# A change to a kernel

A Trainium2 kernel in raw Bass. Each change is traced through the code before it is run; then its result is given, and at the end why.

## The inputs

From the reference program:

~~~python
kernel_name = 'mk_gnn_resnorm_d4_gnn_r32_b4bd69'
~~~

The reference program's inputs, by name, type and shape:

~~~text
x: float32 [50000, 128]
src: int32 [50000]
dst: int32 [50000]
edge_attr_128: float32 [50000, 128]
edge_weight1: float32 [50000, 1]
L0_gnn_W: float32 [128, 128]
L0_gnn_b: float32 [128]
L0_gnn_ln_gamma: float32 [128]
L0_gnn_ln_beta: float32 [128]
L1_gnn_ln_in_g: float32 [128]
L1_gnn_ln_in_b: float32 [128]
L1_gnn_Wq: float32 [3, 128, 256]
L1_gnn_bq: float32 [3, 256]
L1_gnn_Wk: float32 [3, 128, 256]
L1_gnn_bk: float32 [3, 256]
L1_gnn_Wv: float32 [3, 128, 256]
L1_gnn_bv: float32 [3, 256]
L1_gnn_We: float32 [3, 1, 256]
L1_gnn_Wskip: float32 [3, 128, 128]
L1_gnn_bskip: float32 [3, 128]
L1_gnn_ln_g: float32 [3, 128]
L1_gnn_ln_b: float32 [3, 128]
L2_gnn_adj_norm_sp: float32 [1]
L2_gnn_W_l: float32 [128, 128]
L2_gnn_b_l: float32 [128]
L2_gnn_W_r: float32 [128, 128]
L2_gnn_gamma: float32 [128]
L2_gnn_beta: float32 [128]
L3_gnn_Wq: float32 [128, 128]
L3_gnn_bq: float32 [128]
L3_gnn_Wk: float32 [128, 128]
L3_gnn_bk: float32 [128]
L3_gnn_Wv: float32 [128, 128]
L3_gnn_bv: float32 [128]
L3_gnn_We: float32 [128, 128]
L3_gnn_Wskip: float32 [128, 128]
L3_gnn_bskip: float32 [128]
L3_gnn_Wbeta: float32 [384, 1]
L3_gnn_ln_gamma: float32 [128]
L3_gnn_ln_beta: float32 [128]
~~~

## The kernel

This version passes the check below. Parts that the changes do not touch are left out, as marked.

~~~python
from contextlib import ExitStack
import math
import concourse.bass as bass
import concourse.mybir as mybir
import numpy as np
F32 = mybir.dt.float32
BF16 = mybir.dt.bfloat16
F16 = mybir.dt.float16
I32 = mybir.dt.int32
ALU = mybir.AluOpType
ACT = mybir.ActivationFunctionType
AX = mybir.AxisListType
P = 128
D = 128
J = 7
U = 4
SCORE, SHARE = 2, 1
EAHEAD = 5
JN = 7
UB = 8
RING = 4
LEAD, DRAIN = 5, 3
AHEAD = 4
GROUPS = [(0, 4), (4, 7)]
NG = len(GROUPS)
FAR = float(1 << 20)
SMALL = 2.0 ** -70
LOW = -1.0e30
EPS = 1.0e-5
SRC, PLACE, SAME, END, WGT, NODE, OWN1, OWN2, MEAN, REAL = range(10)
FIELDS = 10
def padded(n):
    return -(-n // (P * JN * UB)) * P * JN * UB
def turns(eng, n, body, cut=None):
    cut = 1 if cut is None else min(cut, n - 1)
    body(0)
    if cut > 1:
        with eng.Fori(1, cut) as t:
            body(t)
    for t in range(max(cut, 1), n):
        body(t)
def wait(eng, sem, value, passed=None):
    if isinstance(value, int) and value <= 0:
        return
    eng.wait_ge(sem, value)
    if passed is not None and not isinstance(value, int):
        eng.sem_inc(passed, 1)
class Chain:
    def __init__(self, eng, sem, per=0):
        self.eng, self.sem, self.per, self.base, self.n = eng, sem, per, 0, 0
    def at(self, chunk):
        self.base, self.n = chunk * self.per, 0
    def __call__(self, ins):
        self.n += 1
        ins.then_inc(self.sem, 1)
        self.eng.wait_ge(self.sem, self.base + self.n)
    def end(self):
        assert self.n == self.per, (self.n, self.per)
class Span:
# ... lines 60 to 65 stand in the diff
    def __init__(self, nc, args, outs):
        self.nc = nc
        self.a = args
        self.out = outs
        self.NR = args["x"].shape[0]
        self.COLS = self.NR // P
        self.NB = self.COLS // J
# ... lines 73 to 79 stand in the diff
        handle = self.nc.alloc_semaphore(self.name(what))
        self.sems.append(handle)
        return handle
    def end_phase(self):
        self.nc.clear_and_free_semaphores(self.sems)
        self.nc.all_engine_barrier()
        self.sems = []
    def name(self, what):
        self.names += 1
        return f"{what}_{self.names}"
def rows(table, j=JN):
    n = table.shape[0] // P * P
    return table[0:n].rearrange("(p b j) d -> p b (j d)", p=P, j=j)
def wide(col, n):
    return col.to_broadcast([P, n])
class Chunk:
    def __init__(self, k, t, u, lag=0):
        self.t, self.u = t, u + lag
        self.n = t * UB + self.u
        self.there = not isinstance(t, int) or 0 <= self.n < k.NB
    def slot(self, ring):
        return self.u % ring
    def count(self, per, more):
        return self.n * per + more
    def use(self, ring):
        return self.t * (UB // ring) + self.u // ring
def column(k, t, u, lag, j):
    return Chunk(k, t, u, lag + j // J), j % J
class Steps:
    def __init__(self, eng, sem, passed, shared=False):
        self.passed = passed
        self.eng, self.sem, self.shared, self.per, self.chunk, self.n = eng, sem, shared, None, None, 0
    def at(self, chunk):
        if not self.shared and self.per is not None:
            self.eng.sem_inc(self.passed, 1)
            self.eng.sem_clear(self.sem)
        self.chunk, self.n = chunk, 0
    def put(self, *steps):
        steps[-1].then_inc(self.sem, 1)
        self.n += 1
    def land(self):
        wait(self.eng, self.sem, self.chunk.count(self.per, self.n) if self.shared and self.per is not None else self.n)
    def __call__(self, *independent):
        self.put(*independent)
        self.land()
    def before_form_without_wait(self, passed):
        if self.shared and not isinstance(self.chunk.t, int):
            self.eng.sem_inc(passed, 1)
    def end(self):
        assert self.per in (None, self.n)
        self.per = self.n
class Order:
    def __init__(self, eng, sems, passed):
        self.eng, self.sems, self.passed = eng, sems, passed
        self.count, self.now = [0] * len(sems), 0
    def begin(self, turn):
        self.now = turn % len(self.sems)
        if self.count[self.now]:
            self.eng.wait_ge(self.sems[self.now], self.count[self.now])
            self.eng.sem_inc(self.passed, 1)
            self.eng.sem_clear(self.sems[self.now])
        self.count[self.now] = 0
    def put(self, ins):
        ins.then_inc(self.sems[self.now], 1)
        self.count[self.now] += 1
        return self.now, self.count[self.now]
    def land(self, mark):
        self.eng.wait_ge(self.sems[mark[0]], mark[1])
def walk(k, eng, one, lead, drain, cut=None):
# ... lines 149 to 153 left out
    turns(eng, k.TN, body, cut)
    for u in range(UB, UB + drain):
        one(k.TN - 1, u)
# ... lines 157 to 248 left out
def setup(k):
    nc, A = k.nc, k.a
    NB, COLS, T = k.NB, k.COLS, k.T
    early = k.early
    with ExitStack() as c:
        sb = lambda n, s, d=F32: c.enter_context(nc.sbuf_tensor(k.name(n), s, d))
        ps = lambda n: c.enter_context(nc.psum_tensor(k.name(n), [P, 512], F32))
        sem = lambda n: k.semaphore(n)
# ... lines 257 to 260 left out
        a0, a1, count, before = cols("a0"), cols("a1"), cols("count"), cols("before")
# ... lines 262 to 265 left out
        info = sb("info", [P, COLS, 2], I32)
# ... lines 267 to 282 left out
        table = sb("table", [P, COLS])
# ... lines 284 to 300 left out
        with nc.Block(no_gpsimd_drain=True) as b:
            @b.sync
            def _(sp):
# ... lines 304 to 306 left out
                sp.dma_start(src_i[:], flat(A["src"])).then_inc(loaded, 16)
                sp.dma_start(w_in[:], A["weight"].rearrange("(p c) o -> p (c o)", p=P)).then_inc(loaded, 16)
                src = A["src"].rearrange("(p b j) -> p b j", p=P, j=J)
                def one(t, u):
                    if isinstance(t, int) and t == 0 and u == UB - 1:
                        with nc.allow_non_contiguous_dma(reason="columns of gains"):
                            for tile, ap in k.raw.loads:
                                sp.dma_start(tile, ap).then_inc(raw_in, 16)
                    ch = Chunk(early, t, u, EAHEAD)
                    if ch.there:
                        wait(sp, got_in[ch.slot(UB)], ch.use(UB) * 16 * J)
                        sp.dma_start(idx[:, ch.slot(UB), :], src[:, ch.n, :]).then_inc(idx_in[ch.slot(UB)], 16)
                    ch = Chunk(early, t, u)
                    if ch.there:
                        wait(sp, got_in[ch.slot(UB)], (ch.use(UB) + 1) * 16 * J)
                        sp.dma_start(rows(k.xsrc)[:, ch.n, :], got[:, ch.slot(UB)].rearrange("p j d -> p (j d)")).then_inc(put_out[ch.slot(UB)], 16)
                walk(early, sp, one, EAHEAD, 0)
                sp.wait_ge(raw_in, 16 * len(k.raw.loads))
                sp.wait_ge(made, 1)
                sp.dma_start(k.meta.rearrange("p b f j -> p (b f j)"),
                             rec[:].rearrange("p b f j -> p (b f j)")).then_inc(stored, 16)
                sp.dma_start(k.info.rearrange("(p c) f -> p (c f)", p=P), info[:].rearrange("p c f -> p (c f)")).then_inc(stored, 16)
                sp.dma_start(k.share.rearrange("(p c) f -> p (c f)", p=P), share[:]).then_inc(stored, 16)
                sp.dma_start(k.inner.rearrange("p b j -> p (b j)"), inner[:]).then_inc(stored, 16)
                sp.wait_ge(stored, 64)
                for u in range(UB):
                    sp.wait_ge(put_out[u], early.TN * 16)
            @b.gpsimd
            def _(pool):
                pool.memset(k.ident[:], 0.0).then_inc(pooled, 1)
                pool.memset(k.ones[:], 1.0).then_inc(pooled, 1)
                pool.memset(k.ones_bf[:], 1.0).then_inc(pooled, 1)
                pool.memset(k.root[:], -0.5).then_inc(pooled, 1)
                pool.memset(k.eps[:, 0:1], PieceNorm.LN_SCALE * EPS).then_inc(pooled, 1)
                pool.memset(k.eps[:, 1:2], PieceNorm.LN_SCALE * EPS / 4).then_inc(pooled, 1)
                pool.memset(upper[:], 1.0).then_inc(pooled, 1)
                pool.memset(lower[:], 1.0).then_inc(pooled, 1)
                pool.wait_ge(pooled, 8)
                pool.iota(slot_i[:], pattern=[[1, COLS]], base=0, channel_multiplier=COLS).then_inc(consts, 1)
                pool.affine_select(out=k.ident[:], in_=k.ident[:], compare_op=ALU.not_equal, fill=1.0, base=0,
                                   pattern=[[-1, P]], channel_multiplier=1).then_inc(consts, 1)
                pool.affine_select(out=upper[:], in_=upper[:], compare_op=ALU.is_gt, fill=0.0, base=0,
                                   pattern=[[1, P]], channel_multiplier=-1).then_inc(consts, 1)
                pool.affine_select(out=lower[:], in_=lower[:], compare_op=ALU.is_gt, fill=0.0, base=0,
                                   pattern=[[-1, P]], channel_multiplier=1).then_inc(consts, 1)
                pool.iota(iota_i[:], pattern=[[1, max(COLS, P)]], base=0, channel_multiplier=0).then_inc(consts, 1)
                def one(t, u):
                    ch, i = Chunk(early, t, u), u % UB
                    wait(pool, idx_in[i], (ch.use(UB) + 1) * 16, passed)
                    wait(pool, put_out[i], ch.use(UB) * 16, passed)
                    for j in range(J):
                        pool.indirect_dma_start(got[:, i, j, :], None, A["x"],
                                                bass.IndirectOffsetOnAxis(ap=idx[:, i, j : j + 1], axis=0)).then_inc(got_in[i], 16)
# ... lines 360 to 365 stand in the diff
                    ins = act.activation(end_t[0:n, i, :], part_ps[0:n, i * P : (i + 1) * P], ACT.Copy)
                ins.then_inc(end_copied, 1)
                act.wait_ge(end_copied, 1)
                for i in range(END_BLOCKS):
                    a, z = i * END_COLS, min((i + 1) * END_COLS, COLS)
                    for s in range(3):
                        act.dma_start(k.end_rows[a:z, s, :], end_t[0 : z - a, i, :]).then_inc(end_out, 16)
                act.wait_ge(rooting, 1)
                act.activation(guess[:], rad[:], ACT.Ln).then_inc(rooted, 1)
                act.wait_ge(rooted, 1)
                act.activation(guess[:], guess[:], ACT.Exp, scale=-0.5).then_inc(rooted, 1)
                act.wait_ge(end_out, 16 * 3 * END_BLOCKS)
            @b.vector
            def _(dve):
                step = Chain(dve, done)
                dve.wait_ge(loaded, 80)
                step(dve.tensor_copy(dst[:], dst_i[:]))
                step(dve.tensor_copy(nxt[:], nxt_i[:]))
                step(dve.tensor_copy(prv[:], prv_i[:]))
                step(dve.tensor_tensor(end[:], dst[:], nxt[:], ALU.not_equal))
                dve.nop().then_inc(ended, 1)
                step(dve.tensor_tensor(tmp[:], dst[:], prv[:], ALU.is_equal))
                step(dve.memset(tmp[:, 0:1], 0.0))
                step(dve.tensor_copy(field(recf, SAME), col(tmp)))
                step(dve.tensor_copy(field(recf, END), col(end)))
                step(dve.tensor_copy(field(rec, SRC), col(src_i)))
                step(dve.tensor_copy(field(recf, WGT), col(w_in)))
                step(dve.tensor_copy(k.head_node[:], dst_i[:, 0:1]))
                dve.wait_ge(consts, 5)
                step(dve.tensor_copy(k.spread[:], k.ident[:]))
                step(dve.memset(k.spread[0:1, 0:1], 0.0))
                step(dve.memset(k.spread[0:1, 1:P], -1.0))
                step(dve.tensor_copy(slot[:], slot_i[:]))
                step(dve.tensor_copy(iota[:], iota_i[:]))
                step(dve.tensor_copy(iota_h[:], iota[:]))
                step(dve.tensor_tensor(upto[:], slot[:], end[:], ALU.mult))
                step(dve.tensor_scalar(tmp[:], end[:], -FAR, FAR, ALU.mult, ALU.add))
                step(dve.tensor_tensor(a0[:], upto[:], tmp[:], ALU.add))
                v, o = a0, a1
                for b_ in range(k.BITS):
                    s = 1 << b_
                    step(dve.tensor_tensor(o[:, 0 : COLS - s], v[:, 0 : COLS - s], v[:, s:COLS], ALU.min))
                    step(dve.tensor_copy(o[:, COLS - s : COLS], v[:, COLS - s : COLS]))
                    v, o = o, v
                later = v
                step(dve.scalar_tensor_tensor(tmp[:], end[:], -1.0, upto[:], ALU.add, ALU.add))
                step(dve.memset(lo[:], 0.0))
                step(dve.tensor_tensor_scan(before[:], lo[:], tmp[:], -1.0, ALU.add, ALU.max))
                step(dve.tensor_scalar(head[:], dst[:], dst[:, 0:1], None, ALU.is_equal))
                step(dve.tensor_tensor(head[:], head[:], end[:], ALU.mult))
                step(dve.tensor_reduce(any_end[:], head[:], AX.X, ALU.add))
                step(dve.tensor_tensor(tmp[:], head[:], slot[:], ALU.mult))
# ... lines 418 to 514 left out
                step(dve.tensor_copy(table[:], table_ps[:, 0:COLS]))
# ... lines 516 to 522 left out
                step(dve.tensor_copy(info[:, :, 0], tmp[:]))
# ... lines 524 to 526 left out
                step(dve.tensor_copy(table[:], table_ps[:, 0:COLS]))
# ... lines 528 to 543 left out
                step(dve.tensor_copy(info[:].bitcast(F32)[:, :, 1], guess[:, 1, :]))
# ... lines 545 to 554 left out
            def _(pe):
# ... lines 556 to 572 left out
                def body(t):
                    for u in range(U):
                        blk = t * U + u
                        chunk(blk, u, isinstance(blk, int) and blk == 0, isinstance(blk, int) and blk == NB - 1)
# ... lines 577 to 587 left out
                for n, (give, take) in enumerate(((ends, alone), (alone, ends))):
# ... lines 589 to 592 left out
                    pe.matmul(part_ps[:, 0:COLS], take.hot_t[:, 0, :], table[:], start=True, stop=True)
                    pe.matmul(part2_ps[:, 0:COLS], take.hot_t[:, 1, :], table[:], start=True, stop=True).then_inc(told, 1)
class LogNorm:
    SETS = 1
    def __init__(self, k, c, i):
# ... lines 598 to 606 left out
        self.passed = k.semaphore(f"passed{i}")
        self.radicand, self.logged = k.semaphore(f"radicand{i}"), k.semaphore(f"logged{i}")
        self.guessed = k.semaphore(f"guessed{i}")
        self.rooted, self.applied = k.semaphore(f"rooted{i}"), k.semaphore(f"applied{i}")
# ... lines 611 to 650 left out
class PieceNorm:
    LN_SCALE = 2.0 ** (2.0 / 3.0)
    LIFT = 1.5 * 2.0 ** (1.0 / 3.0)
    def __init__(self, k, c, i, halved=False):
# ... lines 655 to 662 left out
        self.radicand, self.logged = k.semaphore(f"radicand{i}"), k.semaphore(f"logged{i}")
        self.guessed = k.semaphore(f"guessed{i}")
        self.rooted, self.applied = k.semaphore(f"rooted{i}"), k.semaphore(f"applied{i}")
# ... lines 666 to 705 left out
class LogNormTwice(LogNorm):
    SETS = 2
    def __init__(self, k, c, i):
        super().__init__(k, c, i)
        self.applied2 = k.semaphore("applied2")
# ... lines 711 to 715 left out
class Norm:
    def __init__(self, k, c, i):
# ... lines 718 to 723 left out
        self.passed = k.semaphore(f"passed{i}")
        self.radicand, self.powed = k.semaphore(f"radicand{i}"), k.semaphore(f"powed{i}")
        self.rooted, self.applied = k.semaphore(f"rooted{i}"), k.semaphore(f"applied{i}")
# ... lines 727 to 748 left out
class Flow:
    def __init__(self, k, c, n_in, n_out, n_src, fields=True):
        nc = self.nc = k.nc
        self.k, self.c = k, c
        sem = lambda n: k.semaphore(n)
# ... lines 754 to 789 left out
    def run(self, ins, gathers, outs, srcs, weights, dve_stages, act_stages, pool_stages, prep=False, pe_stages=(), sp_stages=(),
            begin=None, sp_end=None, sp_begin=None, pe_begin=None, sp_after=None, fetch=None, bring=None, cut=None):
# ... lines 792 to 800 left out
        with nc.Block(no_gpsimd_drain=True) as b:
            @b.sync
            def _(sp):
                def one(t, u):
                    c = chunk(t, u, LEAD)
                    if c.there:
# ... lines 807 to 812 left out
                        for tile, table in ins:
                            sp.dma_start(tile[:, c.slot(UB)].rearrange("p j d -> p (j d)"),
                                         rows(table)[:, c.n, :]).then_inc(self.loaded[c.slot(UB)], 16)
                    run_stages(sp, sp_stages, t, u)
                    if sp_after and isinstance(t, int) and t == 0 and u in sp_after:
                        sp_after[u](sp)
                    c = chunk(t, u, -DRAIN)
                    if c.there:
                        wait(sp, self.finished, c.count(1, 1), self.passed)
                        for i, table in enumerate(outs):
                            sp.dma_start(rows(table)[:, c.n, :],
# ... lines 824 to 826 left out
                walk(k, sp, one, LEAD, DRAIN, cut)
# ... lines 828 to 832 left out
            def _(pe):
# ... lines 834 to 869 left out
                walk(k, pe, one, LEAD, DRAIN, cut)
            @b.scalar
            def _(act):
# ... lines 873 to 899 left out
                walk(k, act, one, LEAD, DRAIN, cut)
            @b.gpsimd
            def _(pool):
                def gather(pool, c):
                    i = c.slot(UB)
                    wait(pool, self.rec_in[i], (c.use(UB) + 1) * 16, self.passed)
                    for j in range(J):
                        for tile, table, f in gathers:
                            pool.indirect_dma_start(tile[:, i, j, :], None, table,
                                                    bass.IndirectOffsetOnAxis(ap=self.rec[:, i, f, j : j + 1], axis=0)).then_inc(self.got[i], 16)
                stages = ([(AHEAD, fetch or gather)] if fetch or gathers else []) + list(pool_stages)
                walk(k, pool, lambda t, u: run_stages(pool, stages, t, u), LEAD, DRAIN, cut)
            @b.vector
            def _(dve):
                if begin:
                    begin(dve)
                steps = [Steps(dve, k.semaphore(f"done{i}"), self.passed) for i in range(len(dve_stages))]
# ... lines 917 to 923 left out
                walk(k, dve, one, LEAD, DRAIN, cut)
class RowNorm:
    def __init__(self, k, c, i, halved=False):
# ... lines 927 to 930 left out
        self.asked, self.rooted = k.semaphore(f"row_asked{i}"), k.semaphore(f"row_rooted{i}")
# ... lines 932 to 949 left out
        A = k.a
# ... lines 951 to 981 left out
class Prepare:
    def __init__(self, k, c, banks, rooms):
# ... lines 984 to 990 left out
        sem = lambda n: k.semaphore(n)
# ... lines 992 to 1084 left out
            step(dve.tensor_copy(self.sage_b[:, r, :], self.sage_b[:, 0, :]))
        dve.wait_ge(self.turned, 1)
        step(dve.tensor_copy(self.sage[:], self.sets[1][0][:, 0 : 2 * D]))
        dve.nop().then_inc(self.prepared, 1)
    def gates(self, dve, step):
        k, raw, tmp = self.k, self.k.raw, self.tmp
        wb, b4, full = raw.angle_gate, raw.angle_b, self.full
        heads = lambda ap, w: ap.rearrange("p (h w) -> p h w", h=H_A, w=w)
        kv, ee, _, own = angle_parts(raw.angle)
        step(dve.tensor_tensor(wb[:, 0, :], wb[:, 0, :], wb[:, 2, :], ALU.add))
        step(dve.tensor_tensor(wb[:, 1, :], wb[:, 1, :], wb[:, 2, :], ALU.subtract))
        def with_gate(out, v, n):
            step(dve.tensor_copy(out[:, :, 0:W_A], heads(v, W_A)))
            step(dve.tensor_tensor(tmp[0:n], v, wb[0:n, 0, :], ALU.mult))
            step(dve.tensor_reduce(out[:, :, W_A:V_A], heads(tmp[0:n], W_A), AX.X, ALU.add))
        with_gate(heads(kv[:, D:], V_A), raw.angle_v[:, 0, :], P)
        with_gate(heads(ee[:, D:], V_A), raw.angle_v[:, 1, :], P)
        step(dve.tensor_tensor(tmp[:], own[:, 0:D], wb[:, 1, :], ALU.mult))
        step(dve.tensor_reduce(own[:, D : D + 1], tmp[:], AX.X, ALU.add))
        step(dve.tensor_copy(full[:, 0 : 2 * D], b4[:, 0:2, :].rearrange("p s d -> p (s d)")))
        with_gate(heads(full[:, 2 * D :], V_A), b4[:, 2, :], 3)
        split_in_three(step, dve, full, self.rest_a, self.parts_a, self.angle_b[:, 0:QKV], k.ident)
        step(dve.tensor_copy(full[:, 0:D], b4[:, 3, :]))
        step(dve.tensor_tensor(tmp[0:3], b4[:, 3, :], wb[0:3, 1, :], ALU.mult))
        step(dve.tensor_reduce(full[:, D : D + 1], tmp[0:3], AX.X, ALU.add))
        part = slice(0, D + 1)
        split_in_three(step, dve, full[:, part], self.rest_a[:, part], self.parts_a[:, :, part], self.angle_b[:, QKV:], k.ident)
    def bring(self, sp):
        A = self.k.a
        for l, b in enumerate(self.rows):
            for i, n in enumerate(("bq", "bk", "bv")):
                sp.dma_start(b[:, 2 * i * D : 2 * (i + 1) * D], A["L1_gnn_" + n][l].unsqueeze(0)).then_inc(self.rows_in, 16)
            sp.dma_start(b[:, 6 * D : 8 * D], A["L1_gnn_We"][l]).then_inc(self.rows_in, 16)
            sp.dma_start(b[:, 8 * D : 9 * D], A["L1_gnn_bskip"][l].unsqueeze(0)).then_inc(self.rows_in, 16)
    def put_away(self, sp):
        k = self.k
        sp.wait_ge(self.prepared, 1)
        pairs = [(k.conv_w[l], self.w[:, l, :]) for l in range(k.L)] + [(k.conv_b[l], self.b[:, l, :]) for l in range(k.L)]
        pairs += [(k.sage_w, self.sage[:]), (k.sage_b, self.sage_b[:].rearrange("p r d -> p (r d)")),
                  (k.angle_w, k.raw.angle[:]), (k.angle_b, self.angle_b[:])]
        for table, tile in pairs:
            sp.dma_start(table, tile).then_inc(self.saved, 16)
        sp.wait_ge(self.saved, 16 * len(pairs))
CONV_W = 2 * X1 + 4 * D
def gcn(k):
    nc, A = k.nc, k.a
    bc = lambda n: A[n].partition_broadcast(P)
    with ExitStack() as c:
        sb = lambda n, s, d=F32: c.enter_context(nc.sbuf_tensor(k.name(n), s, d))
        sem = lambda n: k.semaphore(n)
        n = Flow(k, c, 1, 2, 1)
        first, second = LogNorm(k, c, 0), LogNormTwice(k, c, 1)
# ... lines 1137 to 1143 stand in the diff
        src_out = [sem(f"src_out{u}") for u in range(UB)]
# ... lines 1145 to 1164 stand in the diff
                pool.indirect_dma_start(own[:, i, j, :], None, A["x"], mine).then_inc(n.got[i], 16)
                if plain(c):
                    pool.indirect_dma_start(where[:, i, j, :], None, k.info.bitcast(F32), source).then_inc(n.got[i], 16)
                else:
                    pool.indirect_dma_start(both[:, i, j, :], None, k.x_info, source).then_inc(n.got[i], 16)
        def weigh(act, c):
            i = c.slot(UB)
            if plain(c):
                act.wait_ge(xs_in[i], (c.use(UB) + 1) * 16)
            n.wait_got(act, c)
            n.wait_rec(act, c)
            wait(act, edged, c.count(1, 2 - RING))
            wait(act, put_out[c.slot(RING)], c.use(RING) * 16)
            wait(act, n.turned, c.count(NG, (1 - RING) * NG))
            for j in range(J):
                act.activation(R(run, c)[:, j, :], xs[:, i, j, :], ACT.Copy, scale=where[:, i, j, 1:2])
                ins = act.activation(R(summed, c)[:, j, :], own[:, i, j, :], ACT.Copy, scale=n.field(c, OWN2)[:, j : j + 1])
            ins.then_inc(weighted, 1)
        def edges(dve, step, c):
            r = c.slot(RING)
            dve.wait_ge(weighted, c.count(1, 1))
            for j in range(J):
                prev = run[:, r, j - 1, :] if j else run[:, (r - 1) % RING, J - 1, :]
                step(dve.scalar_tensor_tensor(run[:, r, j, :], prev, n.field(c, SAME)[:, j : j + 1], run[:, r, j, :], ALU.mult, ALU.add))
            dve.nop().then_inc(edged, 1)
            step(*[dve.scalar_tensor_tensor(summed[:, r, j, :], run[:, r, j, :], n.field(c, OWN1)[:, j : j + 1], summed[:, r, j, :],
                                            ALU.mult, ALU.add) for j in range(J)])
            dve.nop().then_inc(n.prepped, 1)
        def keep(sp, c):
            wait(sp, edged, c.count(1, 1), n.passed)
            sp.dma_start(rows(k.runs)[:, c.n, :], R(run, c).rearrange("p j d -> p (j d)")).then_inc(put_out[c.slot(RING)], 16)
            with nc.allow_non_contiguous_dma(reason="one of two words"):
                sp.dma_start(k.meta[:, c.n, SRC, :], where[:, c.slot(UB), :, 0].bitcast(I32)).then_inc(src_out[c.slot(UB)], 16)
        def kept(sp):
            for u in range(RING):
                sp.wait_ge(put_out[u], k.NB // RING * 16)
            for u in range(UB):
                sp.wait_ge(src_out[u], k.TN * 16)
        def stats(dve, step, c):
            n.wait_z(dve, c)
            first.stats(dve, step, c, R(n.z, c))
        def residual(dve, step, c):
            v = R(y, c)
            dve.wait_ge(first.applied, c.count(1, 1))
            step(dve.tensor_tensor(v, v, every(k.ln_g), ALU.mult))
            step(dve.tensor_tensor(v, v, every(k.ln_b), ALU.add))
            step(dve.scalar_tensor_tensor(v, v, 0.0, own[:, c.slot(UB)], ALU.max, ALU.add))
            second.stats(dve, step, c, v)
        def apply_second(act, c):
            n.wait_stored(act, c)
            act.wait_ge(src_out[c.slot(UB)], (c.use(UB) + 1) * 16)
            second.apply(act, c, R(y, c), R(n.o[0], c))
            second.apply_twice(act, c, R(y, c), R(n.o[1], c))
        side = Prepare(k, c, [n.p_t[0][0], n.p_t[1][0], *n.p_m], [y, n.z, n.o[0]])
        def begin(dve):
            side.vector(dve)
            step = Chain(dve, begun)
            step(dve.memset(run[:, RING - 1, J - 1, :], 0.0))
            step(dve.memset(n.o[1][:, :, :, 0:1], 1.0))
# ... lines 1224 to 1230 stand in the diff
              [], prep=True, sp_stages=[(1, keep)], begin=begin, sp_end=kept,
              pe_begin=side.tensor, sp_after={-4: side.bring, UB - 1: side.put_away}, fetch=fetch, bring=bring, cut=cut)
        head, mine, hint, o, ot, z = [sb(x, s) for x, s in (("head", [P, D]), ("mine", [P, D]), ("hint", [P, 2]), ("o", [P, D]),
                                                             ("ot", [P, D]), ("z1", [P, D]))]
        norms = [RowNorm(k, c, i) for i in range(3)]
        cleared, fetched, joined, done, summed1 = [sem(x) for x in ("cleared", "fetched", "joined", "jdone", "summed1")]
        turned1, copied1, made1, ready, put = [sem(x) for x in ("turned1", "copied1", "made1", "ready", "put")]
        p_j, p_t, p_z = n.p_t[0][0], n.p_t[1][0], n.p_m[0]
        dinv = hint[:, 1:2]
        with nc.Block(no_gpsimd_drain=True) as b:
            @b.gpsimd
            def _(pool):
                pool.memset(head[:], 0.0).then_inc(cleared, 1)
                pool.wait_ge(cleared, 1)
                pool.indirect_dma_start(head[:], None, k.runs, bass.IndirectOffsetOnAxis(ap=k.join_row[:], axis=0),
                                        bounds_check=k.NR - 1, oob_is_err=False).then_inc(fetched, 16)
                pool.indirect_dma_start(mine[:], None, A["x"], bass.IndirectOffsetOnAxis(ap=k.head_node[:], axis=0)).then_inc(fetched, 16)
                pool.indirect_dma_start(hint[:].bitcast(I32), None, k.info, bass.IndirectOffsetOnAxis(ap=k.head_node[:], axis=0)).then_inc(fetched, 16)
                for norm in norms:
                    norm.root(pool)
                pool.wait_ge(ready, 1)
                for table, tile in ((k.res, z), (k.tab[1], o)):
                    pool.indirect_dma_start(table, bass.IndirectOffsetOnAxis(ap=k.join_row[:], axis=0), tile[:], None,
                                            bounds_check=k.NR - 1, oob_is_err=False).then_inc(put, 16)
                pool.wait_ge(put, 32)
            @b.tensor
            def _(pe):
                pe.matmul(p_j[:, 0:D], k.join_t[:], run[:, RING - 1, J - 1, :], start=True, stop=True).then_inc(joined, 1)
                pe.wait_ge(summed1, 1)
                pe.transpose(p_t[:, 0:D], o[:], k.ident[:]).then_inc(turned1, 1)
                pe.matmul(p_z[:, 0:D], k.ones_bf[:], k.b_rows[:, 0, :], start=True, stop=False)
                pe.wait_ge(copied1, 1)
                pe.matmul(p_z[:, 0:D], ot[:], k.w_skip[:], start=False, stop=True).then_inc(made1, 1)
            @b.scalar
            def _(act):
                act.wait_ge(turned1, 1)
                act.activation(ot[:], p_t[:, 0:D], ACT.Copy).then_inc(copied1, 1)
            @b.vector
            def _(dve):
                step = Chain(dve, done)
                dve.wait_ge(fetched, 48)
                step(dve.tensor_scalar(o[:], mine[:], dinv, None, ALU.mult))
                dve.wait_ge(joined, 1)
                step(dve.tensor_tensor(o[:], o[:], p_j[:, 0:D], ALU.add))
                step(dve.tensor_tensor(o[:], o[:], head[:], ALU.add))
                step(dve.tensor_scalar(o[:], o[:], dinv, None, ALU.mult))
                dve.nop().then_inc(summed1, 1)
                dve.wait_ge(made1, 1)
                norms[0].run(dve, step, p_z[:, 0:D], z[:])
                step(dve.tensor_tensor(z[:], z[:], k.ln_g[:], ALU.mult))
                step(dve.tensor_tensor(z[:], z[:], k.ln_b[:], ALU.add))
                step(dve.scalar_tensor_tensor(z[:], z[:], 0.0, mine[:], ALU.max, ALU.add))
# ... lines 1283 to 1289 left out
        self.A = sb("cA", [P, 2, H, J + 1])
# ... lines 1291 to 1354 left out
        sem(x) for x in ("rowed", "exped", "exp_in", "turned", "weighed", "untangled", "msummed", "mdone")]
# ... lines 1356 to 1412 left out
def conv(k, l, table, out):
# ... lines 1414 to 1417 left out
    with ExitStack() as c:
        tile = lambda n, s, d=F32: c.enter_context(nc.sbuf_tensor(k.name(n), s, d))
        sem = lambda n: k.semaphore(n)
# ... lines 1421 to 1499 left out
        of = mt
# ... lines 1501 to 1507 left out
        with nc.Block(no_gpsimd_drain=True) as b:
            @b.sync
            def _(sp):
# ... lines 1511 to 1514 left out
                def one(t, u):
# ... lines 1516 to 1523 left out
                    if c.there:
# ... lines 1525 to 1528 left out
                        for a, z_ in ((0, 2), (3, 6)):
                            sp.dma_start(xd[:, c.slot(UB), a:z_, :].rearrange("p j d -> p (j d)"),
                                         rows(table)[:, c.n, a * D : z_ * D]).then_inc(xd_in[c.slot(UB)], 16)
                    c = Chunk(k, t, u, 2)
                    if c.there:
                        wait(sp, turned, c.count(J, 1 + J), passed)
                        sp.dma_start(flat(own[:, c.slot(2)]), rows(table)[:, c.n, :]).then_inc(own_in[c.slot(2)], 16)
# ... lines 1536 to 1554 left out
            def _(pool):
                def one(t, u):
# ... lines 1557 to 1559 left out
                    for j in range(J):
# ... lines 1561 to 1565 left out
                        if shift and j == 6:
                            if isinstance(t, int) and t == 0 and u == 0:
# ... lines 1568 to 1570 left out
                        pool.indirect_dma_start(xs[:, i, j, 0:D], None, table,
                                                bass.IndirectOffsetOnAxis(ap=rec[:, i, SRC, j : j + 1], axis=0)).then_inc(got_in[i], 16)
                        if j in targets:
                            pool.indirect_dma_start(xd[:, i, j, :], None, table,
# ... lines 1575 to 1585 left out
                pool.indirect_dma_start(mine[:], None, table, row, bounds_check=k.NR - 1, oob_is_err=False).then_inc(fetched, 16)
# ... lines 1587 to 1740 left out
            def _(dve):
# ... lines 1742 to 1824 left out
                def one(t, u):
                    ahead, mid, c, c1, c2, c3, c4, c5 = [Chunk(k, t, u, lag) for lag in (SCORE, SHARE, 0, -1, -2, -3, -4, -5)]
                    early = Chunk(k, t, u, SCORE + 1)
# ... lines 1828 to 1830 left out
                    for j in range(J):
                        if mid.there and j in (0, 1, 4, 5, 6):
                            level(co.FIRST[j], mid)
                        if early.there and j in (2, 3, 4):
                            fill(j - 2, early)
# ... lines 1836 to 1892 left out
def sage(k):
    nc, A = k.nc, k.a
    table, out = k.tab[0], k.tab[1]
    with ExitStack() as c:
        sb = lambda n, s, d=F32: c.enter_context(nc.sbuf_tensor(k.name(n), s, d))
        sem = lambda n: k.semaphore(n)
# ... lines 1899 to 1964 left out
        def sums(pe, c):
            pe.wait_ge(both, c.count(1, 1))
            first = isinstance(c.n, int) and c.n == 0
            final = isinstance(c.n, int) and c.n == k.NB - 1
# ... lines 1969 to 1977 left out
        n.run([(own, table)], [(xs, table, SRC)], [out], lambda c: [R(mean, c), own[:, c.slot(UB)]], [wt[:, 0, :], wt[:, 1, :]],
# ... lines 1979 to 1991 left out
        with nc.Block(no_gpsimd_drain=True) as b:
            @b.gpsimd
            def _(pool):
# ... lines 1995 to 1999 left out
                pool.indirect_dma_start(mine[:], None, table, at_row, bounds_check=k.NR - 1, oob_is_err=False).then_inc(fetched, 16)
# ... lines 2001 to 2077 left out
def batch_norm(k):
    nc = k.nc
    with ExitStack() as c:
        sb = lambda n, s, d=F32: c.enter_context(nc.sbuf_tensor(k.name(n), s, d))
        sem = lambda n: k.semaphore(n)
# ... lines 2083 to 2098 left out
        block = lambda table, c: rows(table)[:, k.NB - 1 - c.n, :]
# ... lines 2100 to 2102 left out
        with nc.Block(no_gpsimd_drain=True) as b:
            @b.sync
            def _(sp):
                def one(t, u):
                    c = Chunk(k, t, u, LEAD)
# ... lines 2108 to 2120 left out
                walk(k, sp, one, LEAD, 2, 1)
# ... lines 2122 to 2173 left out
            def _(pool):
                last = bass.IndirectOffsetOnAxis(ap=k.last_place[:], axis=0)
                for i, table in enumerate((k.tab[1], k.tab[0])):
                    pool.indirect_dma_start(far[:, i, :], None, table, last).then_inc(far_in, 16)
# ... lines 2178 to 2218 left out
def angle(k):
    nc, A = k.nc, k.a
    H, W, V = H_A, W_A, V_A
    table = k.res
    with ExitStack() as c:
        sb = lambda n, s, d=F32: c.enter_context(nc.sbuf_tensor(k.name(n), s, d))
        sem = lambda n: k.semaphore(n)
# ... lines 2226 to 2264 left out
        with nc.Block(no_gpsimd_drain=True) as b:
            @b.sync
            def _(sp):
                def one(t, u):
# ... lines 2269 to 2274 left out
                    if c.there:
# ... lines 2276 to 2279 left out
                        sp.dma_start(flat(own[:, c.slot(UB)]), rows(table)[:, c.n, :]).then_inc(own_in[c.slot(UB)], 16)
# ... lines 2281 to 2291 left out
                for u in range(UB):
                    sp.wait_ge(kept[u], k.TN * 16)
            @b.gpsimd
            def _(pool):
                def one(t, u):
# ... lines 2297 to 2304 left out
                    for j in range(J):
                        if c.there:
                            wait(pool, turned, c.count(J, j + 1 - 2 * J), passed)
                            pool.indirect_dma_start(xs[:, r, j, :], None, table,
# ... lines 2309 to 2572 left out
        mt, zf, mf, of, gf = sb("mt", [P, D]), sb("zf", [P, D + 1]), sb("mf", [P, D]), sb("of", [P, D]), sb("gf", [P, 2])
        cleared, fetched = sem("cleared"), sem("fetched")
        with nc.Block(no_gpsimd_drain=True) as b:
            @b.gpsimd
            def _(pool):
# ... lines 2578 to 2582 left out
                pool.indirect_dma_start(mine[:], None, table, row, bounds_check=k.NR - 1, oob_is_err=False).then_inc(fetched, 16)
# ... lines 2584 to 2590 left out
            @b.scalar
            def _(act):
                merge[1](act)
            @b.vector
            def _(dve):
                merge[2](dve)
        f_turned, f_copied, f_made, f_out, f_low, f_exp, f_put, f_done = [
            sem(n) for n in ("f_turned", "f_copied", "f_made", "f_out", "f_low", "f_exp", "f_put", "f_done")]
        norms = [RowNorm(k, c, 0), RowNorm(k, c, 1, halved=True)]
        with nc.Block(no_gpsimd_drain=True) as b:
            @b.tensor
            def _(pe):
                pe.transpose(p_t[0][:, 0:D], mine[:], k.ident[:]).then_inc(f_turned, 1)
                pe.matmul(p_o[0][:, 0 : D + 1], k.ones_bf[:], b_own[:], start=True, stop=False)
                pe.wait_ge(f_copied, 1)
                pe.matmul(p_o[0][:, 0 : D + 1], mt[:], w_own[:], start=False, stop=True).then_inc(f_made, 1)
            @b.scalar
            def _(act):
                act.wait_ge(f_turned, 1)
                act.activation(mt[:], p_t[0][:, 0:D], ACT.Copy).then_inc(f_copied, 1)
                act.wait_ge(f_low, 1)
                act.activation(gf[:, 0:1], gf[:, 0:1], ACT.Exp, scale=-1.0).then_inc(f_exp, 1)
            @b.vector
            def _(dve):
                step = Chain(dve, f_done)
                step(dve.tensor_reduce(gf[:, 0:1], fix[:, :, W], AX.X, ALU.add))
                step(dve.tensor_copy(heads(mf[:], W), fix[:, :, 0:W]))
                dve.wait_ge(f_made, 1)
                step(dve.tensor_copy(zf[:], p_o[0][:, 0 : D + 1]))
                step(dve.tensor_scalar(gf[:, 0:1], gf[:, 0:1], zf[:, D : D + 1], -80.0, ALU.add, ALU.max))
                dve.nop().then_inc(f_low, 1)
                step(dve.tensor_tensor(zf[:, 0:D], zf[:, 0:D], mf[:], ALU.subtract))
                dve.wait_ge(f_exp, 1)
                step(dve.tensor_scalar(gf[:, 0:1], gf[:, 0:1], 1.0, None, ALU.add))
                step(dve.reciprocal(gf[:, 1:2], gf[:, 0:1]))
                step(dve.scalar_tensor_tensor(of[:], zf[:, 0:D], gf[:, 1:2], mf[:], ALU.mult, ALU.add))
                norms[0].run(dve, step, of[:], of[:])
                step(dve.tensor_tensor(of[:], of[:], k.ln_g[:], ALU.mult))
                step(dve.tensor_tensor(of[:], of[:], k.ln_b[:], ALU.add))
                step(dve.scalar_tensor_tensor(of[:], of[:], 0.0, mine[:], ALU.max, ALU.add))
                norms[1].run(dve, step, of[:], of[:])
                dve.nop().then_inc(f_out, 1)
            @b.gpsimd
            def _(pool):
                for norm_ in norms:
                    norm_.root(pool)
                pool.wait_ge(f_out, 1)
                pool.indirect_dma_start(k.out, bass.IndirectOffsetOnAxis(ap=k.head_out[:], axis=0), of[:], None,
                                        bounds_check=k.NR - 1, oob_is_err=False).then_inc(f_put, 16)
                pool.wait_ge(f_put, 16)
def build(nc, args, out, n_nodes):
    args["n_nodes"] = n_nodes
    k = Net(nc, args, out)
# ... lines 2644 to 2649 stand in the diff
    k.runs = dram("runs", [k.NR, D])
    k.states = dram("states", [k.NR, KEPT])
    k.info = dram("info", [k.NR, 2], I32)
    k.share = dram("share", [k.NR, 1])
    k.inner = dram("inner", [P, k.NB, J], I32)
    k.angles = dram("angles", [k.NR, KEPT_A])
    k.L = args["L1_gnn_Wq"].shape[0]
    k.conv_w = [dram(f"conv_w{l}", [P, CONV_W]) for l in range(k.L)]
    k.conv_b = [dram(f"conv_b{l}", [3, D], BF16) for l in range(k.L)]
    k.end_rows = dram("end_rows", [k.COLS, 3, P], BF16)
    k.sage_w, k.sage_b = dram("sage_w", [P, 2 * D]), dram("sage_b", [3, GROUPS[0][1] * D], BF16)
    k.angle_w, k.angle_b = dram("angle_w", [P, ANGLE_W]), dram("angle_b", [3, QKV + D + 1], BF16)
    k.meta = dram("meta", [P, k.NB, FIELDS, J], I32)
    with ExitStack() as c:
        sb = lambda n, s, d=F32: c.enter_context(nc.sbuf_tensor(k.name(n), s, d))
        k.ident, k.ones = sb("ident", [P, P]), sb("ones", [P, P])
        k.join, k.join_t, k.no_join = sb("join", [P, P]), sb("join_t", [P, P]), sb("no_join", [P, P])
        k.root, k.eps = sb("root", [P, 1]), sb("eps", [P, 2])
        k.last_place, k.bn_col = sb("last_place", [P, 1], I32), sb("bn_col", [P, 2])
        k.head_out = sb("head_out", [P, 1], I32)
        k.join_row, k.head_node, k.joined = sb("join_row", [P, 1], I32), sb("head_node", [P, 1], I32), sb("joined", [P, 1])
        k.b_rows = sb("b_rows", [3, GROUPS[0][1], D], BF16)
        k.ln_g, k.ln_b = sb("ln_g", [P, D]), sb("ln_b", [P, D])
        k.w_all = sb("w_all", [P, CONV_W])
        k.w_qk, k.w_own = k.w_all[:, 0 : 2 * X1], k.w_all[:, 2 * X1 : 2 * X1 + 2 * D]
        k.w_val = k.w_all[:, 2 * X1 + 2 * D : CONV_W].rearrange("p (h d) -> p h d", h=2)
        k.spread = sb("spread", [P, P])
        k.w_skip, k.b_skip = k.w_own[:, 0:D], k.w_val[0:3, 0, :]
        k.bn = k.w_qk[:, 0 : 2 * D].rearrange("p (a d) -> p a d", a=2)
        k.ones_bf = sb("ones_bf", [3, P], BF16)
        with ExitStack() as raw:
# ... lines 2681 to 2686 stand in the diff
        for l in range(k.L):
            conv(k, l, src, dst)
            k.end_phase()
            src, dst = dst, src
        sage(k)
        k.end_phase()
        batch_norm(k)
        k.end_phase()
        angle(k)
        k.end_phase()
_ORDER = {"x": "x", "src": "src", "dst": "dst", "edge_attr_128": "edge", "edge_weight1": "weight"}
def kernel(**inputs):
    import concourse.bacc as _bacc
    from concourse.bass_utils import run_bass_kernel_spmd as _run
    nc = _bacc.Bacc("TRN2", target_bir_lowering=False, num_devices=1)
    n = inputs["x"].shape[0]
    nr = padded(n)
    def fill(a, rows_, value):
        return np.concatenate([a, np.full((rows_,) + a.shape[1:], value, a.dtype)])
    arrays, args = {}, {}
    for name, a in inputs.items():
        if name == "L2_gnn_adj_norm_sp":
            continue
        a = np.ascontiguousarray(a)
        if name in ("x", "edge_attr_128", "edge_weight1", "src"):
            a = fill(a, nr - n, 0)
        elif name == "dst":
            a = np.concatenate([np.full((1,), -1, a.dtype), a, np.full((nr - n,), n, a.dtype), np.full((1,), -1, a.dtype)])
        arrays[f"in_{name}"] = a
        args[_ORDER.get(name, name)] = nc.dram_tensor(f"in_{name}", a.shape, mybir.dt.from_np(a.dtype), kind="ExternalInput").ap()
    out = nc.dram_tensor("out_0", (nr, D), F32, kind="ExternalOutput").ap()
    build(nc, args, out, n)
    r = _run(nc, [arrays], core_ids=[0])
    return r.results[0]["out_0"][0:n]
~~~

## The check

Each version is built for the chip and then run in the instruction-level simulator with its race detector on. The run must end, and the outputs must be finite and agree with the reference within bounds. A version can fail by a data race, a semaphore race, a deadlock, NaN or inf, wrong values, a read of memory that it has not written, or a refusal by the build. The simulator fills memory that was never written with NaN and refuses most reads of bytes that still belong to an earlier tile. The race detector takes semaphore waits and drains, with what follows from them, as order. Queue order serves between TensorE's matmuls and transposes, except in the row-tile case below; on another engine it does not order a compute instruction's write after an earlier compute instruction's read, whatever the distance. It also counts as data races, when nothing orders them, two engines on one PSUM bank and 32-partition quadrant, reads included; two matmuls from different row tiles of one tiling mode into one bank and quadrant; and two Pool instructions in which different Q7 cores both read or both write the same 16 partitions, the cores being counted from each operand's start partition. A wait on an engine's compute instruction covers its earlier compute instructions. Most reads of SBUF or PSUM bytes last written under another tensor's name are refused, padding included.

## Change 1, to the kernel above

~~~diff
--- before.py
+++ after.py
@@ -60,6 +60,9 @@
     def __init__(self, blocks):
         self.TN, self.NB = blocks, blocks * UB
 PIECES = 32
+PLACES = 8
+def pieces(table, n):
+    return table.rearrange("(q r) d -> q r d", q=n)
 END_COLS = P // J * J
 END_BLOCKS = 4
 class Net:
@@ -73,7 +76,7 @@
         self.T = self.NB // U
         self.TN = self.COLS // (JN * UB)
         self.BITS = (self.COLS - 1).bit_length()
-        self.early = Span(max(1, min(self.TN * 5 // 7, self.TN - 1)))
+        self.early = Span(1)
         self.names = 0
         self.sems = []
     def semaphore(self, what):
@@ -360,6 +363,8 @@
                 walk(early, pool, one, 0, 0)
             @b.scalar
             def _(act):
+                for q in range(PIECES):
+                    act.dma_start(pieces(k.x_info, PIECES)[q, :, 0:D], pieces(A["x"], PIECES)[q]).then_inc(k.x_copied, 16)
                 act.wait_ge(end_turned, 1)
                 for i in range(END_BLOCKS):
                     n = min(END_COLS, COLS - i * END_COLS)
@@ -1137,7 +1142,7 @@
         own, = n.x
         both = sb("both", [P, UB, J, D + 2])
         xs, where = both[:, :, :, 0:D], both[:, :, :, D : D + 2]
-        xs_in, x_ready = [sem(f"xs_in{u}") for u in range(UB)], sem("x_ready")
+        xs_in = [sem(f"xs_in{u}") for u in range(UB)]
         run, summed, y = n.ring("run", RING), n.ring("summed", RING), n.ring("y", RING)
         weighted, edged, begun = sem("weighted"), sem("edged"), sem("begun")
         put_out = [sem(f"put_out{u}") for u in range(RING)]
@@ -1145,20 +1150,18 @@
         R = lambda t, c: t[:, c.slot(RING)]
         every = lambda g: g[:].unsqueeze(1).to_broadcast([P, JN, D])
         plain = lambda c: not isinstance(c.n, int) or c.n < k.early.NB
-        def pieces(table):
-            return table.rearrange("(q r) d -> q r d", q=PIECES)
         def bring(sp, c):
             if plain(c):
                 sp.dma_start(xs[:, c.slot(UB)], rows(k.xsrc)[:, c.n, :].rearrange("p (j d) -> p j d", j=J)).then_inc(xs_in[c.slot(UB)], 16)
-            if not isinstance(c.n, int) or c.n < PIECES:
-                sp.dma_start(pieces(k.x_info)[c.n, :, 0:D], pieces(A["x"])[c.n]).then_inc(x_ready, 16)
+            if isinstance(c.n, int) and c.n < PLACES:
                 with nc.allow_non_contiguous_dma(reason="two words beside each row"):
-                    sp.dma_start(pieces(k.x_info)[c.n, :, D : D + 2], pieces(k.info.bitcast(F32))[c.n]).then_inc(x_ready, 16)
+                    sp.dma_start(pieces(k.x_info, PLACES)[c.n, :, D : D + 2], pieces(k.info.bitcast(F32), PLACES)[c.n]).then_inc(k.x_placed, 16)
         def fetch(pool, c):
             i = c.slot(UB)
             wait(pool, n.rec_in[i], (c.use(UB) + 1) * 16, n.passed)
             if not plain(c) and c.n == k.early.NB:
-                pool.wait_ge(x_ready, PIECES * 32)
+                pool.wait_ge(k.x_copied, PIECES * 16)
+                pool.wait_ge(k.x_placed, PLACES * 16)
             for j in range(J):
                 mine = bass.IndirectOffsetOnAxis(ap=n.rec[:, i, NODE, j : j + 1], axis=0)
                 source = bass.IndirectOffsetOnAxis(ap=n.rec[:, i, SRC, j : j + 1], axis=0)
@@ -1224,7 +1227,7 @@
         n.z_free = first.applied
         n.finished = second.applied2
         n.n_got = 2
-        cut = max(1, min(k.early.TN, PIECES // UB) - (LEAD + UB - 1) // UB)
+        cut = 1
         n.run([], [], [k.res, k.tab[1]], lambda c: [R(summed, c)], [k.w_skip],
               [(3, edges), (0, stats), (-1, residual), (0, first.root), (-1, second.root)],
               [(4, weigh), (-2, apply_second), (0, first.log), (-1, second.log), (0, lambda act, c: first.apply(act, c, R(n.z, c), R(y, c)))],
@@ -2644,6 +2647,7 @@
     k.N = n_nodes
     dram = lambda n, s, d=F32: nc.dram_tensor(n, s, d, kind="Internal").ap()
     k.xsrc = dram("xsrc", [k.NR, D])
+    k.x_copied, k.x_placed = nc.alloc_semaphore("x_copied"), nc.alloc_semaphore("x_placed")
     k.x_info = dram("x_info", [k.NR, D + 2])
     k.tab = [dram("tab0", [k.NR, D]), dram("tab1", [k.NR, D])]
     k.res = dram("res", [k.NR, D])
@@ -2681,6 +2685,7 @@
             k.raw = Raw(k, raw)
             setup(k)
             k.end_phase()
+            k.sems += [k.x_copied, k.x_placed]
             gcn(k)
             k.end_phase()
         src, dst = k.tab[1], k.tab[0]
~~~

### Trace

1. Hunks in order.
 - Span area: a new constant `PLACES = 8` and a module-level `pieces(table, n)`.
 - Net: `self.early = Span(1)`, so `early.TN` = 1 and `early.NB` = 8.
 - Setup, scalar engine: 32 DRAM-to-DRAM copies of `x` into `k.x_info[:, 0:D]`, each adding 16 to `k.x_copied`.
 - Gcn: `x_ready` is dropped, and so is the local `pieces`.
 - `bring`: the `x` copies go. The two-word copies become 8 larger ones on `k.x_placed`.
 - `fetch`: the one wait becomes two, 32·16 = 512 and 8·16 = 128.
 - `cut = 1`.
 - Build: two semaphores are allocated, then appended to `k.sems` between setup and gcn.

2. Sizes. `COLS` is a multiple of 56. Setup uses four `END_BLOCKS` of `END_COLS` = 126 with `z - a` rows, so `COLS` must exceed 378 for the last block to hold rows, and `table_ps[:, 0:COLS]` lies in a 512-wide bank. `COLS` is therefore 392, 448 or 504, and TN is 7, 8 or 9. NR = 128·COLS is divisible by 32 and by 8. For TN = 8, NR is 57344, a copy piece is 1792 rows and a place piece is 7168 rows. Both `x` and `x_info` have NR rows, `x` through `fill(a, nr - n, 0)`, so source and destination shapes agree: [1792, 128] and [7168, 2].

3. Is each new DMA legal? Both are float32 to float32, since `k.info.bitcast(F32)` reads the int table as words, so there is no cast. The Trainium skill ties casts and accumulation to the Pool queue; a plain copy from the scalar queue is hardware-generated and allowed. The descriptor limit there is 65,535 per engine. A place piece has one 8-byte run per row, 7168 runs; 7168 is a multiple of 16, which gives 448 per engine. The two-word slice stays under `allow_non_contiguous_dma`; the copy has a 128-element contiguous last dimension. Nothing is refused here.

4. Setup with TN = 1. `turns` sets `cut = 1 if cut is None else ...`, runs `body(0)`, no `Fori`, and `range(1, 1)` is empty. The body of `walk` is partly left out, but its lead trips are those that every walk with a lead depends on. Sync trips: at u = -5 the ahead chunk is n = 0, at u = 2 it is n = 7, at u = 3 it is n = 8 and `there` is false. Each `idx` slot is loaded once; `got_in` is awaited at 0, which `wait` skips. At u = 0 to 7 the store waits `got_in[u]` ≥ 16·7 = 112. Pool waits `idx_in[u]` ≥ 16 and issues 7 gathers, giving exactly 112. The final wait is `put_out[u]` ≥ `early.TN * 16` = 16, one store each. The raw loads still trigger at t = 0, u = 7. No count is off.

5. Is `k.xsrc` still written wherever it is read? Setup stores chunks 0 to 7. In gcn `plain(c)` is `c.n < 8`, and only then does `bring` load `rows(k.xsrc)[:, c.n, :]`, and only then does `weigh` wait `xs_in[i]` ≥ 16. Chunks 0 to 7 use slots 0 to 7 once each. The read set equals the written set.

6. `cut = 1` in gcn. `turns` gives min(1, TN-1) = 1: `body(0)`, then Python calls for t = 1 to TN-1. All chunk numbers are integers, so `not isinstance(c.n, int)` no longer makes any chunk plain. `wait` with an integer does not touch `passed`. `Chunk.count` and `Chunk.use` are plain arithmetic: chunk 8 reached at t = 0, u = 4 with lag 4 has use 0 + 8//8 = 1, the same as t = 1, u = 0. A first-trip, a middle-trip and a last-trip chunk all get absolute counts.

7. Are all `x_placed` increments issued? `bring` is given the lead chunk c = t·8 + u + 5, so n = 0 to 7 come at t = 0, u = -5 to 2. The test `isinstance(c.n, int) and c.n < PLACES` holds for all eight: 128 in total, the awaited value. `x_copied` reaches 32·16 = 512, also the awaited value. Each wait asks for the full sum, so the sharing hazard of several DMAs on one semaphore, which the Trainium skill warns of for intermediate values, does not apply.

8. Can Pool's earlier wait deadlock? Pool meets it at fetch of chunk 8, its u = 4. By then it has issued fetches 0 to 7. Sync must issue place 7 at its u = 2; before that come `keep` for chunks 0, 1 and 2 (lag 1, u = -1 to 1), which wait `edged` ≥ 1, 2, 3. Those need gathers of chunks 0 to 2 only, issued before the wait. `side.put_away` comes at u = 7, after place 7, and `side.bring` at u = -4 has no wait in its lines. The copies were issued by the scalar engine at the head of its setup block, with no wait in front. No cycle.

9. Who orders `k.x_info` before the gathers? The gather `both[:, i, j, :] <- k.x_info` reads 130 words of arbitrary rows. The writers are the 32 copies (columns 0 to 127) and the 8 places (columns 128, 129), together all rows. Pool's two waits stand before the `for j` loop of chunk 8, and later chunks follow on the same engine. Both writers are covered in full. Between the writers: a place may run while a copy is in flight, but their columns are disjoint. The source `k.info` is stored by sync in setup, waited through `stored` ≥ 64, and the barrier of `end_phase` follows.

10. Do the copies in flight across `end_phase` meet a clear? `k.sems` at that point holds the setup semaphores; `k.x_copied` came from `nc.alloc_semaphore` in `build` and is not in the list. It is appended only before gcn. At gcn's end both are cleared, after Pool has awaited 512 and 128, their last increments, and after the blocks that contain that wait. Since TN ≥ 7, chunk 8 exists and the wait is really emitted. No increment can follow the clear.

11. Buffer reuse at the new border. Chunk 8 writes `both` slot 0, whose earlier readers are `weigh` of chunk 0 (reads `xs` and `where`) and `keep` of chunk 0 (reads `where`). Fetch is held by `rec_in[0]` ≥ 32, behind sync's record load, whose waits are in the left-out lines 807 to 812. The unchanged `where` gather into the same slot already needed those readers to be done under the same hold, and `weigh` reads `xs` and `where` in the same instructions. Sync's `xs` load of chunk 0 precedes that `weigh` by its `xs_in` wait. The move from `xs` by sync to `both` by Pool adds no reader.

12. Counts per chunk: both branches issue two gathers per j on `n.got[i]`, in keeping with `n.n_got = 2`. Semaphore number: setup gains two, gcn loses `x_ready` and gains two; the full total cannot be formed, and the growth is one or two.

13. Weighing. No step leaves a fault. The riskiest access is the gather from `k.x_info` at chunk 8, which now comes far earlier than before, with copies begun in another phase; it is closed by `pool.wait_ge(k.x_copied, PIECES * 16)` and `pool.wait_ge(k.x_placed, PLACES * 16)`, whose sums match the issued transfers. The forecast is that the version passes; the remaining doubt lies in the left-out record waits and the semaphore total.

Verdict before the run: it passes the check (chance of passing: 88 in 100).

### Result

The version passed the check.

## Why change 1 passed

A near version failed with a semaphore race:

~~~text
SemaphoreRace: Pool (I-2686) clears semaphore 100:x_copied_1 from 512 to 0 but is not ordered after these increments of it, which may then land after it:
  Activation (I-330) (incremented it to 16)
  Activation (I-331) (incremented it to 32)
  Activation (I-332) (incremented it to 48)
  Activation (I-333) (incremented it to 64)
  Activation (I-334) (incremented it to 80)
  Activation (I-335) (incremented it to 96)
  Activation (I-336) (incremented it to 112)
  Activation (I-337) (incremented it to 128)
~~~

From that version to this one:

~~~diff
--- before.py
+++ after.py
@@ -2648,5 +2648,5 @@
     dram = lambda n, s, d=F32: nc.dram_tensor(n, s, d, kind="Internal").ap()
     k.xsrc = dram("xsrc", [k.NR, D])
-    k.x_copied, k.x_placed = k.semaphore("x_copied"), k.semaphore("x_placed")
+    k.x_copied, k.x_placed = nc.alloc_semaphore("x_copied"), nc.alloc_semaphore("x_placed")
     k.x_info = dram("x_info", [k.NR, D + 2])
     k.tab = [dram("tab0", [k.NR, D]), dram("tab1", [k.NR, D])]
@@ -2686,4 +2686,5 @@
             setup(k)
             k.end_phase()
+            k.sems += [k.x_copied, k.x_placed]
             gcn(k)
             k.end_phase()
~~~

The easiest place to break is the lifetime of `k.x_copied`. Its increments come from 32 `act.dma_start(...)` copies issued in setup, while its only wait, `pool.wait_ge(k.x_copied, PIECES * 16)`, stands in gcn. Between the two, `k.end_phase()` runs `clear_and_free_semaphores(self.sems)`.

In the near version the semaphore came from `k.semaphore("x_copied")`, and that helper does `self.sems.append(handle)`. The `end_phase` after setup therefore cleared it. No line printed in setup waits for those copies, so nothing ordered the clear after their completions. The message says this: Pool "clears semaphore 100:x_copied_1 from 512 to 0" while Activation's increments "may then land after it".

Here `nc.alloc_semaphore("x_copied")` keeps the handle out of `k.sems` during setup, and `k.sems += [k.x_copied, k.x_placed]` adds it only before `gcn(k)`. The clear then comes at the end of gcn, after Pool's wait for the full 32·16 = 512. `k.x_placed` gets its 8·16 = 128 and is awaited in gcn, so it is covered too.

The rule, that a clear must be ordered after every earlier increment, comes from the message; the full count of 16 per DMA as completion comes from the Trainium skill's DMA page.

On a chip. No chip run of this version is shown, and a pass in the simulator leaves that open.

The trace in hindsight. The forecast was right. Step 10 decided it: it checked that the handles lie outside `k.sems` at the first clear and that Pool's waits for 512 and 128 precede the second. Steps 7 and 9 recount correctly: eight places, 32 copies, all rows and both column ranges covered. Step 4's 16·7 = 112 holds. 

Step 11 rested on the left-out record waits, step 4 partly on the omitted body of `walk`, and step 12 could not form the semaphore total; the pass settles these doubts for the simulated build and run only.

To carry over. When a DMA is issued in one phase and awaited in a later one, check which list its semaphore is in at the clear between them, and that a wait for the full count stands before the clear that does take it.
